# A change to a kernel

A Trainium2 kernel in raw Bass. Each change is traced through the code before it is run; then its result is given, and at the end why.

## The inputs

From the reference program:

~~~python
kernel_name = 'mk_adj_preln_d2_adj_256_a7e1ba'
~~~

The reference program's inputs, by name, type and shape:

~~~text
x: float32 [8, 2048, 256]
adj: int32 [2048, 2048]
L0_gnn_Wq: float32 [256, 256]
L0_gnn_bq: float32 [256]
L0_gnn_Wk: float32 [256, 256]
L0_gnn_bk: float32 [256]
L0_gnn_Wv: float32 [256, 256]
L0_gnn_bv: float32 [256]
L0_gnn_Wo: float32 [256, 256]
L0_gnn_bo: float32 [256]
L0_gnn_gamma: float32 [256]
L0_gnn_beta: float32 [256]
L1_gnn_W: float32 [256, 256]
L1_gnn_a: float32 [128]
~~~

## The kernel

This version passes the check below. Parts that the changes do not touch are left out, as marked.

~~~python
import math
import concourse.bass as bass
from concourse import mybir
from contextlib import ExitStack
ALU = mybir.AluOpType
ACT = mybir.ActivationFunctionType
AX_X = mybir.AxisListType.X
F32 = mybir.dt.float32
F16 = mybir.dt.float16
I32 = mybir.dt.int32
U8 = mybir.dt.uint8
RMAX = bass.bass_isa.ReduceOp.max
P = 128
IW = 512
# ... lines 15 to 17 left out
ALPHA = 0.2
# ... lines 19 to 23 left out
def layer0(nc, x, adjT, wqT, bq, wkT, bk, wvT, bv, woT, bo, gamma, beta, x1):
    B, N, F = x.shape
    NT = N // P
    KT = F // P
    D = F // 4
    PAIRS = F // (2 * D)
    IB = N // IW
    NCH = N // CHUNK
    JC = CHUNK // P
    assert PAIRS == KT == 2 and 2 * D == P and JC == 2 and NT % EBUF == 0
    LO, HI = math.exp(-CLIP), math.exp(CLIP)
    G_TR, G_V, G_QK, G_WO = KT * NT // 4, NT // 2, 2 * IB, NT // 2
    G_FIRST = G_TR + G_QK + G_V
    G_B = G_QK + G_TR + G_WO + G_QK + G_V
    T_IB, T_PR, T_B = NT, IB * NT, PAIRS * IB * NT
    C_IB, C_PR, C_B = NCH, IB * NCH, PAIRS * IB * NCH
    S_K, S_Q = 8 * 16, 4 * 16
    with ExitStack() as ctx_:
        def sb(name, shape, dt):
            return ctx_.enter_context(nc.sbuf_tensor(name, shape, dt))
        def sem(name):
            return ctx_.enter_context(nc.semaphore(name))
        mask = sb("a_mask", [P, NT, N], U8)
        h = sb("a_h", [P, NT, F], F32)
        xr = sb("a_xr", [P, NT, F], F32)
        o = sb("a_o", [P, NT, F], F32)
        hT = sb("a_hT", [P, KT, N], F32)
# ... lines 51 to 63 left out
        rz = sb("a_rz", [P, 2, IW], F32)
        ident = sb("a_ident", [P, P], F32)
        ones = sb("a_ones", [P, D], F32)
        half_neg = sb("a_half", [P, NT], F32)
        stats = sb("a_stats", [P, NT, 6], F32)
# ... lines 69 to 73 left out
        sc = ctx_.enter_context(nc.psum_tensor("a_sc", [P, 4, IW], F32))
        num = ctx_.enter_context(nc.psum_tensor("a_num", [P, 2, IW], F32))
        den = ctx_.enter_context(nc.psum_tensor("a_den", [P, 2, IW], F32))
        weights_in = sem("a_weights_in")
        adj_in = [sem("a_adj_in0"), sem("a_adj_in1")]
        mask_built = sem("a_mask_built")
        const_ready = sem("a_const_ready")
        x_in = sem("a_x_in")
        xr_in = sem("a_xr_in")
        x1_stored = sem("a_x1_stored")
        stats_made = sem("a_stats_made")
        waited = sem("a_waited")
        mv_ready = sem("a_mv_ready")
        pool_step = sem("a_pool_step")
        rstd_ready = sem("a_rstd_ready")
        shift_ready = sem("a_shift_ready")
# ... lines 90 to 100 left out
        p_ready = sem("a_p_ready")
        p_used = sem("a_p_used")
# ... lines 103 to 108 left out
        out_ready = sem("a_out_ready")
        block = ctx_.enter_context(nc.Block())
        def stage(t):
            return e[:, 2 * (t % 2):2 * (t % 2) + 2, :, :].rearrange("p a b n -> p (a b n)").bitcast(I32)
        def rows_of(dram, b):
            return dram[bass.ds(b, 1), :, :].rearrange("a (t p) f -> p (a t) f", p=P)
# ... lines 115 to 149 left out
            def batch(b, nxt):
                sp.dma_start(xr[:], rows_of(x, b)).then_inc(xr_in, 16)
                if nxt:
                    sp.dma_start(h[:], rows_of(x, b + 1)).then_inc(x_in, 16)
                stack(g_qk1(b))
                if nxt:
                    stack(g_qk_next(b))
                sp.wait_ge(out_ready, b + 1)
                sp.dma_start(rows_of(x1, b), o[:]).then_inc(x1_stored, 16)
# ... lines 159 to 179 left out
            def batch(b, nxt):
                if nxt:
                    make_rstd(2 * b + 1, mv_x, rstd_x)
                pool.wait_ge(o_ready, (b + 1) * NT)
                nc.gpsimd.tensor_tensor(o[:], o[:], spread(bo_r[:], NT), ALU.add).then_inc(bias_added, 1)
                nc.gpsimd.tensor_tensor(xr[:], xr[:], spread(beta_r[:], NT), ALU.add).then_inc(bias_added, 1)
                make_rstd(2 * b + (2 if nxt else 1), mv_o, rstd_o)
# ... lines 187 to 193 left out
            def make_h(t):
                nc.scalar.activation(h[:, t, :], h[:, t, :], ACT.Relu, bias=shift_x[:, t:t + 1],
                                     scale=rstd_x[:, t:t + 1]).then_inc(h_ready, 1)
# ... lines 197 to 236 left out
            def batch(b, nxt):
                attend(b, 0, nxt)
                high_halves(g_qk1(b), 1)
                act.wait_ge(x1_stored, 16 * b + 16)
                attend(b, 1, nxt)
                if nxt:
                    high_halves(g_qk_next(b), 0)
# ... lines 244 to 257 left out
            def stats_of(src, t):
                nc.vector.bn_stats(stats[:, t, :], src[:, t, :]).then_inc(stats_made, 1)
            def aggregate(k, mv):
                dve.wait_ge(stats_made, (k + 1) * NT)
                dve.sem_inc(waited, 1)
                for t in range(NT):
                    last = nc.vector.bn_aggr(mv[:, t, :], stats[:, t, :])
                last.then_inc(mv_ready, 1)
            def make_shift(k):
                dve.wait_ge(rstd_ready, k + 1)
                nc.vector.scalar_tensor_tensor(shift_x[:], mv_x[:, :, 0], -1.0, rstd_x[:], ALU.mult,
                                               ALU.mult).then_inc(shift_ready, 1)
# ... lines 270 to 287 left out
            def weigh(at, ib, jt):
                slot = e[:, jt % EBUF, :, :]
                dve.wait_ge(exp_ready, at + 1)
                nc.vector.scalar_tensor_tensor(slot, slot, HI, spread(mask[:, jt, bass.ds(ib * IW, IW)], 2),
                                               ALU.min, ALU.mult).then_inc(masked, 1)
                dve.wait_ge(masked, at + 1)
                nc.vector.tensor_scalar(slot, slot, LO, None, ALU.max).then_inc(p_ready, 1)
# ... lines 295 to 327 left out
            def finish(t):
                return nc.vector.scalar_tensor_tensor(o[:, t, :], o[:, t, :], rstd_o[:, t:t + 1], xr[:, t, :],
                                                      ALU.mult, ALU.add)
# ... lines 331 to 395 left out
        def _(pe):
            pe.wait_ge(const_ready, 2)
            pe.sem_inc(p_used, EBUF)
            def group(g):
                pe.wait_ge(group_free, g + 1)
# ... lines 401 to 427 left out
            def project_context(first):
                for g in range(G_WO):
# ... lines 430 to 435 left out
                    last.then_inc(group_ready, 1)
            def score(ib, jt):
# ... lines 438 to 443 left out
                last.then_inc(scores_ready, 1)
            def apply(at, done, jt, pr):
                c = (jt // JC) % 2
                if jt % JC == 0:
                    pe.wait_ge(chunk_free, done + 1)
                pe.wait_ge(p_ready, at + 1)
# ... lines 450 to 454 left out
                for hd in range(2):
                    last = nc.tensor.matmul(den[hd * D:(hd + 1) * D, c, :], ones[:],
                                            e[:, jt % EBUF, hd, :], start=first, stop=final)
                last.then_inc(p_used, 1)
            def attend(b, pr):
                t0, c0 = b * T_B + pr * T_PR, b * C_B + pr * C_PR
                pe.wait_ge(k_stacked, (b * PAIRS + pr + 1) * S_K)
                pe.wait_ge(q_stacked, (b * PAIRS + pr + 1) * S_Q)
                score(0, 0)
                score(0, 1)
                def block_of(ib, last):
                    for jt in range(NT):
                        at = t0 + ib * T_IB + jt
                        if jt + 2 < NT or not last:
                            pe.wait_ge(exp_ready, at + 1)
                            score(ib + (jt + 2) // NT, (jt + 2) % NT)
                        apply(at, c0 + ib * C_IB + jt // JC, jt, pr)
                with pe.Fori(0, IB - 1) as ib:
                    block_of(ib, False)
                block_of(IB - 1, True)
            def batch(b, nxt):
                pe.wait_ge(group_free, g_qk1(b) + 4)
                attend(b, 0)
                project_qk(g_qk1(b), 1)
                pe.wait_ge(group_free, g_qk1(b) + G_QK + 4)
                attend(b, 1)
                if nxt:
                    transpose_h(g_tr_next(b), (b + 1) * NT)
                pe.wait_ge(ctx_done, b + 1)
                project_context(g_wo(b, nxt))
                if nxt:
                    pe.wait_ge(group_free, g_tr_next(b) + G_TR + 4)
                    project_qk(g_qk_next(b), 0)
                    project_v(g_v_next(b))
            transpose_h(0, 0)
            pe.wait_ge(weights_in, 160)
            pe.wait_ge(group_free, G_TR + 4)
            project_qk(G_TR, 0)
            project_v(G_TR + G_QK)
# ... lines 494 to 526 stand in the diff
        neg = sb("b_neg", [P, 2 * TK, P], F32)
        wx = sb("b_wx", [P, KT, FX], F32)
        a_r = sb("b_a", [P, 2 * D], F32)
        wa = sb("b_wa", [P, HEADS, D], F32)
        ident = sb("b_ident", [P, P], F32)
        ones = sb("b_ones", [P, 32], F32)
        ones_h = sb("b_ones_h", [P, 1], F16)
        lone = sb("b_lone", [1, N], F32)
        mean_v = sb("b_mean_v", [1, F], F32)
# ... lines 536 to 542 stand in the diff
        rz = sb("b_rz", [P, TK, 2, 2], F32)
        stats = sb("b_stats", [P, NT, 6], F32)
        mv = sb("b_mv", [P, NT, 2], F32)
        var_eps, half_neg = sb("b_var", [P, NT], F32), sb("b_half", [P, NT], F32)
        rstd, shift = sb("b_rstd", [P, NT], F32), sb("b_shift", [P, NT], F32)
        num = ctx_.enter_context(nc.psum_tensor("b_num", [P, 2, 2, IW], F32))
        den = ctx_.enter_context(nc.psum_tensor("b_den", [P, 2, IW], F32))
        pj = ctx_.enter_context(nc.psum_tensor("b_pj", [P, 2, IW], F32))
        weights_in = sem("b_weights_in")
        adj_in = [sem("b_adj_in0"), sem("b_adj_in1")]
        mask_built = sem("b_mask_built")
        mask_h_used = sem("b_mask_h_used")
        lone_ready = sem("b_lone_ready")
        const_ready = sem("b_const_ready")
        pool_step = sem("b_pool_step")
# ... lines 558 to 566 stand in the diff
        h_ready = sem("b_h_ready")
        prep_ready = sem("b_prep_ready")
        prep_free = sem("b_prep_free")
        s_c_ready = sem("b_s_c_ready")
        dmax_ready = sem("b_dmax_ready")
# ... lines 572 to 578 stand in the diff
        r_ready = sem("b_r_ready")
        p_ready = sem("b_p_ready")
        p_used = sem("b_p_used")
        sums_copied = sem("b_sums_copied")
        end_ready = sem("b_end_ready")
        end_free = sem("b_end_free")
        neg_ready = sem("b_neg_ready")
        neg_exp = sem("b_neg_exp")
# ... lines 587 to 617 stand in the diff
            pool.memset(half_neg[:], -0.5).then_inc(pool_step, 1)
            pool.memset(ones[:], 1.0).then_inc(const_ready, 1)
            pool.memset(ones_h[:], 1.0).then_inc(const_ready, 1)
            pool.wait_ge(pool_step, 2)
            pool.affine_select(out=ident[:], in_=ident[:], compare_op=ALU.not_equal, fill=1.0, base=0,
                               pattern=[[-1, P]], channel_multiplier=1).then_inc(const_ready, 1)
            with pool.Fori(0, B) as b:
                pool.wait_ge(mv_ready, b + 1)
                pool.sem_inc(waited, 1)
                nc.gpsimd.tensor_scalar(var_eps[:], mv[:, :, 1], EPS, None, ALU.add).then_inc(pool_step, 1)
                pool.wait_ge(pool_step, b + 3)
                nc.gpsimd.tensor_tensor(rstd[:], var_eps[:], half_neg[:], ALU.pow).then_inc(rstd_ready, 1)
                pool.wait_ge(dmax_ready, b + 1)
                pool.sem_inc(waited, 1)
                nc.gpsimd.partition_all_reduce(top[:], dmax[:], P, RMAX).then_inc(top_ready, 1)
# ... lines 633 to 683 stand in the diff
                for part in range(2):
                    if n:
                        dve.wait_ge(wa_step, 2 * n)
                    nc.vector.tensor_tensor(wa[:], wx[:, kt, 0:F].rearrange("p (h d) -> p h d", h=HEADS),
                                            spread(a_r[:, part * D:(part + 1) * D], HEADS), ALU.mult).then_inc(wa_step, 1)
                    dve.wait_ge(wa_step, 2 * n + 1)
                    nc.vector.reduce_sum(wx[:, kt, F + part * HEADS:F + (part + 1) * HEADS], wa[:],
                                         axis=AX_X).then_inc(wa_step, 1)
# ... lines 692 to 833 stand in the diff
                            nc.tensor.matmul(num[k * D:(k + 1) * D, s, ib, :],
                                             mean_v[0:1, pr * P + k * D:pr * P + (k + 1) * D], alone,
                                             start=True, stop=False)
                    for ib in range(2):
                        alone = lone[0:1, rows + ib * IW:rows + (ib + 1) * IW]
                        for k in range(2):
                            c = 2 * k + ib
                            nc.tensor.matmul(den[c * 32:(c + 1) * 32, s, :], ones[0:1, :], alone,
# ... lines 842 to 852 stand in the diff
                                c = 2 * k + ib
                                last = nc.tensor.matmul(den[c * 32:(c + 1) * 32, s, :], g32[:, jt, 2 * pr + k, :],
# ... lines 855 to 863 stand in the diff
    from concourse import mybir as _mybir
    from concourse.bass_utils import run_bass_kernel_spmd as _run
    nc = _bacc.Bacc("TRN2", target_bir_lowering=False, num_devices=1)
    arrays = {}
    def put(name, a):
        a = _np.ascontiguousarray(a)
        arrays[name] = a
        return nc.dram_tensor(name, a.shape, _mybir.dt.from_np(a.dtype), kind="ExternalInput").ap()
    x = _np.asarray(inputs["x"])
    B, N, F = x.shape
    f32 = _mybir.dt.float32
    x_d = put("x", x)
    adjT = put("adjT", _np.asarray(inputs["adj"]).T)
    wT = {k: put(f"w{k}T", _np.asarray(inputs[f"L0_gnn_W{k}"]).T) for k in "qkvo"}
    bc = {k: put(f"b{k}", _np.asarray(inputs[f"L0_gnn_b{k}"]).reshape(F // P, P).T) for k in "qk"}
# ... lines 879 to 881 left out
    x1 = nc.dram_tensor("x1", (B, N, F), f32, kind="Internal").ap()
    s_rows = nc.dram_tensor("s_rows", (4 * N // P, P), f32, kind="Internal").ap()
    out = nc.dram_tensor("out", (B, N, F), f32, kind="ExternalOutput").ap()
    layer0(nc, x_d, adjT, wT["q"], bc["q"], wT["k"], bc["k"], wT["v"], br["v"], wT["o"], br["o"], gamma, beta, x1)
    layer1(nc, x1, adjT, w1, a1, s_rows, out)
    r = _run(nc, [arrays], core_ids=[0])
    return r.results[0]["out"]
~~~

## The check

Each version is built for the chip and then run in the instruction-level simulator with its race detector on. The run must end, and the outputs must be finite and agree with the reference within bounds. A version can fail by a data race, a semaphore race, a deadlock, NaN or inf, wrong values, a read of memory that it has not written, or a refusal by the build. The simulator fills memory that was never written with NaN and refuses most reads of bytes that still belong to an earlier tile.

## Change 1, to the kernel above

~~~diff
--- before.py
+++ after.py
@@ -494,33 +494,46 @@
             with pe.Fori(0, B - 1) as b:
                 batch(b, True)
             batch(B - 1, False)
-def layer1(nc, x1, adjT, w, a, s_rows_dram, out):
+def layer1(nc, x1, adjT, w, a, s_dram, out):
     B, N, F = x1.shape
     NT, KT, D = N // P, F // P, F // 4
     HEADS = F // D
     HW = 2 * IW
-    HALVES = N // HW
     FX = F + 2 * HEADS
-    NH = KT * HALVES
+    NH = KT * N // HW
+    TB = NH * NT
     PB = 4
     TK = IW // P
     G_TR, G_PJ = KT * NT // 4, NT
     G_PREP = G_TR + G_PJ + 2
-    G_END = 1 + HALVES
-    assert HALVES == 2 and KT == 2 and G_PREP % 2 == 0 and (NH * G_END) % 2 == 0
+    G_END = 3
+    ROWS, MEAN = G_PREP - 2, G_PREP - 1
+    assert NH == 4 and KT == 2 and NT == 16
+    behind = {t: [] for t in range(TB)}
+    for n in range(NH):
+        for k in range(G_END):
+            behind[n * NT + 2 + k].append(("end", n - 1, k))
+    for i, t in enumerate((31, 32, 33, 37)):
+        behind[t] += [("prep", 2 * i), ("prep", 2 * i + 1)]
+    for i in range(G_PJ // 2):
+        behind[38 + i] += [("prep", G_TR + 2 * i), ("prep", G_TR + 2 * i + 1)]
+    behind[49].append(("prep", ROWS))
+    behind[53].append(("prep", MEAN))
+    order = [g for t in range(TB) for g in behind[t]]
     with ExitStack() as ctx_:
         def sb(name, shape, dt):
             return ctx_.enter_context(nc.sbuf_tensor(name, shape, dt))
         def sem(name):
             return ctx_.enter_context(nc.semaphore(name))
         mask = sb("b_mask", [P, NT, N], U8)
-        xin = sb("b_x", [P, NT, F], F32)
-        h = sb("b_h", [P, NT, F], F32)
+        hv = sb("b_hv", [P, NT, F], F32)
+        u = sb("b_u", [P, NT, F], F32)
         hT = sb("b_hT", [P, KT, N], F32)
-        v = sb("b_v", [P, NT, FX], F32)
+        sd = sb("b_sd", [P, NT, 2 * HEADS], F32)
         g32 = sb("b_g32", [P, NT, HEADS, 32], F32)
         r = sb("b_r", [P, HEADS, N], F32)
         p = sb("b_p", [P, PB, 2, HW], F32)
+        xr = sb("b_xr", [P, 2, 2 * TK, P], F32)
         num_s = sb("b_num_s", [P, 2, 2, IW], F32)
         den_s = sb("b_den_s", [P, 2, IW], F32)
         y = sb("b_y", [P, 2 * TK, P], F32)
@@ -536,7 +549,7 @@
         s_c = sb("b_s_c", [P, HEADS, NT], F32)
         s_rows = sb("b_s_rows", [HEADS * NT, P], F32)
         g = sb("b_g", [P, HEADS, NT], F32)
-        q = sb("b_q", [P, HEADS, NT], F32)
+        q, q_next = sb("b_q", [P, HEADS, NT], F32), sb("b_q_next", [P, HEADS, NT], F32)
         dmax = sb("b_dmax", [P, HEADS], F32)
         top = sb("b_top", [P, HEADS], F32)
         top_g, top_q = sb("b_top_g", [P, HEADS], F32), sb("b_top_q", [P, HEADS], F32)
@@ -558,9 +571,10 @@
         wa_step = sem("b_wa_step")
         wx_ready = sem("b_wx_ready")
         x_in = sem("b_x_in")
-        out_stored = sem("b_out_stored")
+        xr_in = [sem("b_xr_in0"), sem("b_xr_in1")]
+        out_stored = [sem("b_out_stored0"), sem("b_out_stored1")]
+        stats_made = sem("b_stats_made")
         waited = sem("b_waited")
-        stats_made = sem("b_stats_made")
         mv_ready = sem("b_mv_ready")
         rstd_ready = sem("b_rstd_ready")
         shift_ready = sem("b_shift_ready")
@@ -572,7 +586,8 @@
         top_ready = sem("b_top_ready")
         tops_scaled = sem("b_tops_scaled")
         gq_ready = sem("b_gq_ready")
-        u_ready = sem("b_u_ready")
+        q_taken = sem("b_q_taken")
+        u_ready = [sem("b_u_ready0"), sem("b_u_ready1")]
         s_out = sem("b_s_out")
         s_in = [sem(f"b_s_in{i}") for i in range(HEADS)]
         relu_r = sem("b_relu_r")
@@ -587,31 +602,89 @@
         elu_step = sem("b_elu_step")
         out_ready = sem("b_out_ready")
         block = ctx_.enter_context(nc.Block())
+        def groups_of(first, nxt):
+            return [g for g in order if (nxt or g[0] == "end") and not (first and g[:2] == ("end", -1))]
+        def bank_of(first, nxt):
+            begin = G_PREP if first else G_PREP + len(groups_of(True, True))
+            assert len(groups_of(False, True)) % 2 == 0
+            return {g: (begin + i) % 2 for i, g in enumerate(groups_of(first, nxt))}
+        def last_banks():
+            used = G_PREP + len(groups_of(True, True)) + len(groups_of(False, False))
+            return [(used + k) % 2 for k in range(G_END)]
+        def batches(eng, batch):
+            batch(0, True, True)
+            with eng.Fori(1, B - 1) as b:
+                batch(b, False, True)
+            batch(B - 1, False, False)
         def stage(t):
             return p[:, t % 2, :, :].rearrange("p a n -> p (a n)").bitcast(I32)
         def stage_h(t):
             return p[:, 2 + t % 2, 0, :].bitcast(F16)
+        def rows_of(dram, b):
+            return dram[bass.ds(b, 1), :, :].rearrange("a (t p) f -> p (a t) f", p=P)
+        def part_of(dram, b, n):
+            rows = dram[bass.ds(b, 1), (n % 2) * HW:(n % 2 + 1) * HW, (n // 2) * P:(n // 2 + 1) * P]
+            return rows.rearrange("a (t p) f -> p (a t) f", p=P)
         @block.sync
         def _(sp):
+            sp.dma_start(hv[:], rows_of(x1, 0)).then_inc(x_in, 16)
             sp.dma_start(wx[:, :, 0:F], w.rearrange("(k p) n -> p k n", p=P)).then_inc(weights_in, 16)
             sp.dma_start(a_r[:], a.rearrange("(a n) -> a n", a=1).broadcast_to([P, 2 * D])).then_inc(weights_in, 16)
             for t in range(NT):
                 if t >= 2:
                     sp.wait_ge(mask_built, 2 * (t - 1))
                 sp.dma_start(stage(t), adjT[t * P:(t + 1) * P, :]).then_inc(adj_in[t % 2], 16)
-            sp.sem_inc(out_stored, 16)
-            with sp.Fori(0, B) as b:
-                sp.wait_ge(out_stored, 16 * b + 16)
-                sp.dma_start(xin[:], x1[bass.ds(b, 1), :, :].rearrange("a (t p) f -> p (a t) f", p=P)).then_inc(x_in, 16)
-                sp.wait_ge(prep_free, (b + 1) * G_PREP)
-                sp.dma_start(s_rows_dram, s_rows[:]).then_inc(s_out, 16)
+            def rows_out(b):
+                sp.wait_ge(prep_free, b * G_PREP + ROWS + 1)
+                sp.sem_inc(waited, 1)
+                sp.dma_start(s_dram, s_rows[:]).then_inc(s_out, 16)
                 sp.wait_ge(s_out, 16 * b + 16)
-                for hd in range(HEADS):
-                    row = s_rows_dram[hd * NT:(hd + 1) * NT, :].rearrange("(a t) p -> a (t p)", a=1)
+                sp.sem_inc(waited, 1)
+            def spread_s(b, heads):
+                for hd in heads:
+                    row = s_dram[hd * NT:(hd + 1) * NT, :].rearrange("(a t) p -> a (t p)", a=1)
                     sp.dma_start(r[:, hd, :], row.broadcast_to([P, N])).then_inc(s_in[hd], 16)
-                sp.wait_ge(out_ready, b + 1)
-                sp.dma_start(out[bass.ds(b, 1), :, :].rearrange("a (t p) f -> p (a t) f", p=P), xin[:]).then_inc(out_stored, 16)
-            sp.wait_ge(out_stored, 16 * (B + 1))
+            def load_part(b, n, first):
+                if not (first and n < 2):
+                    sp.wait_ge(out_stored[n % 2], 16 * (2 * b + n // 2))
+                    sp.sem_inc(waited, 1)
+                sp.dma_start(xr[:, n % 2, :, :], part_of(x1, b, n)).then_inc(xr_in[n % 2], 16)
+            def store_part(b, n):
+                sp.wait_ge(out_ready, b * NH + n + 1)
+                sp.sem_inc(waited, 1)
+                sp.dma_start(part_of(out, b, n), xr[:, n % 2, :, :]).then_inc(out_stored[n % 2], 16)
+            def batch(b, first, nxt):
+                load_part(b, 0, first)
+                if not first:
+                    sp.wait_ge(p_ready, b * TB)
+                    sp.sem_inc(waited, 1)
+                spread_s(b, (2, 3))
+                if nxt:
+                    sp.wait_ge(u_ready[1], b + 1)
+                    sp.sem_inc(waited, 1)
+                    sp.dma_start(hv[:], rows_of(x1, b + 1)).then_inc(x_in, 16)
+                if not first:
+                    store_part(b - 1, 3)
+                load_part(b, 1, first)
+                store_part(b, 0)
+                load_part(b, 2, first)
+                store_part(b, 1)
+                load_part(b, 3, first)
+                if nxt:
+                    for hd in (2, 3):
+                        sp.wait_ge(s_in[hd], 16 * b + 16)
+                        sp.sem_inc(waited, 1)
+                    rows_out(b + 1)
+                    sp.wait_ge(p_ready, b * TB + TB // 2)
+                    sp.sem_inc(waited, 1)
+                    spread_s(b + 1, (0, 1))
+                store_part(b, 2)
+            rows_out(0)
+            spread_s(0, (0, 1))
+            batches(sp, batch)
+            store_part(B - 1, 3)
+            for k in range(2):
+                sp.wait_ge(out_stored[k], 16 * B * NH // 2)
         @block.gpsimd
         def _(pool):
             pool.memset(ident[:], 0.0).then_inc(pool_step, 1)
@@ -633,51 +706,179 @@
         @block.scalar
         def _(act):
             nc.scalar.preload_act_table_set("natural_log_exp_and_others")
-            with act.Fori(0, B) as b:
+            def make_h(b):
                 act.wait_ge(shift_ready, b + 1)
                 for t in range(NT):
-                    nc.scalar.activation(h[:, t, :], xin[:, t, :], ACT.Relu, bias=shift[:, t:t + 1],
+                    nc.scalar.activation(hv[:, t, :], hv[:, t, :], ACT.Relu, bias=shift[:, t:t + 1],
                                          scale=rstd[:, t:t + 1]).then_inc(h_ready, 1)
-                for k in range(G_TR):
-                    act.wait_ge(prep_ready, b * G_PREP + k + 1)
-                    nc.scalar.activation(hT[:, k % KT, (k // KT) * IW:(k // KT + 1) * IW], pj[:, k % 2, :],
+            def move_group(b, k, bank):
+                act.wait_ge(prep_ready, b * G_PREP + k + 1)
+                if k < G_TR:
+                    nc.scalar.activation(hT[:, k % KT, (k // KT) * IW:(k // KT + 1) * IW], pj[:, bank, :],
                                          ACT.Copy).then_inc(prep_free, 1)
-                for t in range(G_PJ):
-                    act.wait_ge(prep_ready, b * G_PREP + G_TR + t + 1)
-                    nc.scalar.activation(v[:, t, :], pj[:, (G_TR + t) % 2, 0:FX], ACT.Copy).then_inc(prep_free, 1)
-                act.wait_ge(prep_ready, b * G_PREP + G_PREP - 1)
-                nc.scalar.activation(mean_v[:], pj[0:1, 0, 0:F], ACT.Copy, scale=1.0 / N).then_inc(prep_free, 1)
-                act.wait_ge(prep_ready, b * G_PREP + G_PREP)
-                nc.scalar.activation(s_rows[:], pj[0:HEADS * NT, 1, 0:P], ACT.Copy).then_inc(prep_free, 1)
+                elif k < G_TR + G_PJ:
+                    nc.scalar.activation(hv[:, k - G_TR, :], pj[:, bank, 0:F], ACT.Copy)
+                    nc.scalar.activation(sd[:, k - G_TR, :], pj[:, bank, F:FX], ACT.Copy).then_inc(prep_free, 1)
+                elif k == ROWS:
+                    nc.scalar.activation(s_rows[:], pj[0:HEADS * NT, bank, 0:P], ACT.Copy).then_inc(prep_free, 1)
+                else:
+                    nc.scalar.activation(mean_v[:], pj[0:1, bank, 0:F], ACT.Copy, scale=1.0 / N).then_inc(prep_free, 1)
+            def make_gq(b):
                 act.wait_ge(tops_scaled, b + 1)
                 for hd in range(HEADS):
-                    d = v[:, :, F + HEADS + hd]
+                    d = sd[:, :, HEADS + hd]
                     nc.scalar.activation(g[:, hd, :], d, ACT.Exp, bias=top_g[:, hd:hd + 1], scale=ALPHA)
-                    last = nc.scalar.activation(q[:, hd, :], d, ACT.Exp, bias=top_q[:, hd:hd + 1], scale=1.0 - ALPHA)
+                    last = nc.scalar.activation(q_next[:, hd, :], d, ACT.Exp, bias=top_q[:, hd:hd + 1],
+                                                scale=1.0 - ALPHA)
                 last.then_inc(gq_ready, 1)
-                for hd in range(HEADS):
+            def make_r(b, heads):
+                for hd in heads:
                     act.wait_ge(s_in[hd], 16 * b + 16)
                     nc.scalar.activation(r[:, hd, :], r[:, hd, :], ACT.Relu, bias=top[:, hd:hd + 1]).then_inc(relu_r, 1)
                     act.wait_ge(relu_r, b * HEADS + hd + 1)
                     nc.scalar.activation(r[:, hd, :], r[:, hd, :], ACT.Exp, scale=ALPHA - 1.0).then_inc(r_ready, 1)
-                for n in range(NH):
-                    act.wait_ge(p_used, PB + (b * NH + n + 1) * NT)
-                    nc.scalar.activation(den_s[:, n % 2, :], den[:, n % 2, :], ACT.Copy).then_inc(sums_copied, 1)
-                    nc.scalar.activation(num_s[:, n % 2, :, :], num[:, n % 2, :, :], ACT.Copy).then_inc(sums_copied, 1)
-                    act.wait_ge(neg_ready, b * NH + n + 1)
-                    nc.scalar.activation(neg[:], neg[:], ACT.Exp).then_inc(neg_exp, 1)
+            def copy_sums(b, n):
+                act.wait_ge(p_used, PB + (b * NH + n + 1) * NT)
+                nc.scalar.activation(den_s[:, n % 2, :], den[:, n % 2, :], ACT.Copy).then_inc(sums_copied, 1)
+                nc.scalar.activation(num_s[:, n % 2, :, :], num[:, n % 2, :, :], ACT.Copy).then_inc(sums_copied, 1)
+            def exp_neg(b, n):
+                act.wait_ge(neg_ready, b * NH + n + 1)
+                nc.scalar.activation(neg[:], neg[:], ACT.Exp).then_inc(neg_exp, 1)
+            def batch(b, first, nxt):
+                at = bank_of(first, nxt)
+                def move(k0, k1):
+                    if nxt:
+                        for k in range(k0, k1):
+                            move_group(b + 1, k, at[("prep", k)])
+                if not first:
+                    copy_sums(b - 1, 3)
+                make_r(b, (2, 3))
+                if not first:
+                    exp_neg(b - 1, 3)
+                copy_sums(b, 0)
+                exp_neg(b, 0)
+                if nxt:
+                    make_h(b + 1)
+                copy_sums(b, 1)
+                move(0, 6)
+                exp_neg(b, 1)
+                move(6, G_TR + G_PJ)
+                copy_sums(b, 2)
+                move(ROWS, ROWS + 1)
+                if nxt:
+                    make_gq(b + 1)
+                    move(MEAN, MEAN + 1)
+                exp_neg(b, 2)
+                if nxt:
+                    make_r(b + 1, (0, 1))
+            make_h(0)
+            for k in range(G_PREP):
+                move_group(0, k, k % 2)
+            make_gq(0)
+            make_r(0, (0, 1))
+            batches(act, batch)
+            copy_sums(B - 1, 3)
+            exp_neg(B - 1, 3)
         @block.vector
         def _(dve):
-            dve.wait_ge(const_ready, 2)
+            def stats_of(t):
+                nc.vector.bn_stats(stats[:, t, :], hv[:, t, :]).then_inc(stats_made, 1)
+            def aggregate(b):
+                dve.wait_ge(stats_made, (b + 1) * NT)
+                dve.sem_inc(waited, 1)
+                for t in range(NT):
+                    last = nc.vector.bn_aggr(mv[:, t, :], stats[:, t, :])
+                last.then_inc(mv_ready, 1)
+            def make_shift(b):
+                dve.wait_ge(rstd_ready, b + 1)
+                nc.vector.scalar_tensor_tensor(shift[:], mv[:, :, 0], -1.0, rstd[:], ALU.mult,
+                                               ALU.mult).then_inc(shift_ready, 1)
+            def take_s(b):
+                dve.wait_ge(prep_free, b * G_PREP + G_TR + G_PJ)
+                nc.vector.tensor_copy(s_c[:].rearrange("p h t -> p t h"), sd[:, :, 0:HEADS]).then_inc(s_c_ready, 1)
+                nc.vector.reduce_max(dmax[:], sd[:, :, HEADS:].rearrange("p t h -> p h t"),
+                                     axis=AX_X).then_inc(dmax_ready, 1)
+            def scale_top(b):
+                dve.wait_ge(top_ready, b + 1)
+                nc.vector.tensor_scalar(top_g[:], top[:], -ALPHA, None, ALU.mult)
+                nc.vector.tensor_scalar(top_q[:], top[:], ALPHA - 1.0, None, ALU.mult).then_inc(tops_scaled, 1)
+            def make_u(b, hd):
+                dve.wait_ge(gq_ready, b + 1)
+                cols = slice(hd * D, (hd + 1) * D)
+                gain = g[:, hd, :].rearrange("p (t z) -> p t z", z=1)
+                nc.vector.tensor_tensor(u[:, :, cols], hv[:, :, cols], gain.broadcast_to([P, NT, D]), ALU.mult)
+                last = nc.vector.tensor_copy(g32[:, :, hd, :], gain.broadcast_to([P, NT, 32]))
+                if hd % 2:
+                    last.then_inc(u_ready[hd // 2], 1)
+            def weigh(b, n, jt):
+                dve.wait_ge(p_used, b * TB + n * NT + jt + 1)
+                cols = slice((n % 2) * HW, (n % 2 + 1) * HW)
+                for k in range(2):
+                    hd = 2 * (n // 2) + k
+                    last = nc.vector.scalar_tensor_tensor(p[:, jt % PB, k, :], r[:, hd, cols], q[:, hd, jt:jt + 1],
+                                                          mask[:, jt, cols], ALU.max, ALU.mult)
+                last.then_inc(p_ready, 1)
+            def finish_sums(b, n, banks):
+                m = b * NH + n
+                dve.wait_ge(end_ready, m * G_END + 1)
+                sums = pj[:, banks[0], :].rearrange("p (k c z) -> p k c z", k=TK, c=4)[:, :, :, 0]
+                nc.vector.reciprocal(rz[:].rearrange("p k a c -> p k (a c)"), sums).then_inc(end_free, 1)
+                dve.wait_ge(end_free, m * G_END + 1)
+                for ib in range(2):
+                    dve.wait_ge(end_ready, m * G_END + 2 + ib)
+                    scale = rz[:, :, :, ib].rearrange("p k (a z) -> p k a z", z=1).broadcast_to([P, TK, 2, D])
+                    nc.vector.tensor_tensor(y[:, ib * TK:(ib + 1) * TK, :].rearrange("p k (a d) -> p k a d", a=2),
+                                            pj[:, banks[1 + ib], :].rearrange("p (k a d) -> p k a d", k=TK, a=2),
+                                            scale, ALU.mult).then_inc(end_free, 1)
+                dve.wait_ge(end_free, (m + 1) * G_END)
+                nc.vector.tensor_scalar(neg[:], y[:], 0.0, None, ALU.min).then_inc(neg_ready, 1)
+            def finish_elu(b, n):
+                m = b * NH + n
+                dve.wait_ge(neg_exp, m + 1)
+                nc.vector.scalar_tensor_tensor(y[:], y[:], 0.0, neg[:], ALU.max, ALU.add).then_inc(elu_step, 1)
+                dve.wait_ge(xr_in[n % 2], 16 * (2 * b + n // 2) + 16)
+                dve.wait_ge(elu_step, m + 1)
+                part = xr[:, n % 2, :, :]
+                nc.vector.scalar_tensor_tensor(part, y[:], -1.0, part, ALU.add, ALU.add).then_inc(out_ready, 1)
+            def batch(b, first, nxt):
+                at = bank_of(first, nxt)
+                if not first:
+                    dve.wait_ge(p_ready, b * TB)
+                nc.vector.tensor_copy(q[:], q_next[:]).then_inc(q_taken, 1)
+                dve.wait_ge(q_taken, b + 1)
+                for n in range(NH):
+                    if n % 2 == 0:
+                        dve.wait_ge(r_ready, b * HEADS + n + 2)
+                    for jt in range(NT):
+                        weigh(b, n, jt)
+                        i = n * NT + jt
+                        if i in (4, 5):
+                            make_u(b, i - 2)
+                        if jt == 6 and not (first and n == 0):
+                            bb, nn = (b, n - 1) if n else (b - 1, 3)
+                            finish_sums(bb, nn, [at[("end", n - 1, k)] for k in range(G_END)])
+                        if jt == 9 and not (first and n == 0):
+                            finish_elu(*((b, n - 1) if n else (b - 1, 3)))
+                        if nxt:
+                            if 10 <= i < 10 + NT:
+                                if i == 10:
+                                    dve.wait_ge(x_in, 16 * b + 32)
+                                stats_of(i - 10)
+                            if i == 26:
+                                aggregate(b + 1)
+                            if i == 28:
+                                make_shift(b + 1)
+                            if i == 49:
+                                take_s(b + 1)
+                            if i == 50:
+                                scale_top(b + 1)
+                            if i in (52, 53):
+                                make_u(b + 1, i - 52)
+            dve.wait_ge(x_in, 16)
             for t in range(NT):
-                dve.wait_ge(adj_in[t % 2], 16 * (t // 2 + 1))
-                nc.vector.tensor_scalar(mask[:, t, :], stage(t), 0.0, None, ALU.is_gt).then_inc(mask_built, 1)
-                if t >= 2:
-                    dve.wait_ge(mask_h_used, t - 1)
-                nc.vector.tensor_scalar(stage_h(t), stage(t), 0.0, None, ALU.is_gt).then_inc(mask_built, 1)
-            dve.wait_ge(mask_h_used, NT)
-            nc.vector.tensor_scalar(lone[:], num[0:1, :, :, :].rearrange("p a b n -> p (a b n)"), 0.0, None,
-                                    ALU.is_equal).then_inc(lone_ready, 1)
+                stats_of(t)
+            aggregate(0)
+            make_shift(0)
             dve.wait_ge(weights_in, 32)
             n = 0
             for kt in range(KT):
@@ -692,142 +893,77 @@
                     n += 1
             dve.wait_ge(wa_step, 2 * n)
             dve.sem_inc(wx_ready, 1)
-            dve.sem_inc(end_free, 2 * G_END)
-            def weigh(b, n, jt):
-                at = (b * NH + n) * NT + jt
-                dve.wait_ge(p_used, at + 1)
-                cols = slice((n % 2) * HW, (n % 2 + 1) * HW)
-                for k in range(2):
-                    hd = 2 * (n // 2) + k
-                    last = nc.vector.scalar_tensor_tensor(p[:, jt % PB, k, :], r[:, hd, cols], q[:, hd, jt:jt + 1],
-                                                          mask[:, jt, cols], ALU.max, ALU.mult)
-                last.then_inc(p_ready, 1)
-            def finish_sums(b, n):
-                m = b * NH + n
-                first = n * G_END
-                dve.wait_ge(end_ready, m * G_END + 1)
-                sums = pj[:, first % 2, :].rearrange("p (k c z) -> p k c z", k=TK, c=4)[:, :, :, 0]
-                nc.vector.reciprocal(rz[:].rearrange("p k a c -> p k (a c)"), sums).then_inc(end_free, 1)
-                dve.wait_ge(end_free, 2 * G_END + m * G_END + 1)
-                for ib in range(2):
-                    dve.wait_ge(end_ready, m * G_END + 2 + ib)
-                    scale = rz[:, :, :, ib].rearrange("p k (a z) -> p k a z", z=1).broadcast_to([P, TK, 2, D])
-                    nc.vector.tensor_tensor(y[:, ib * TK:(ib + 1) * TK, :].rearrange("p k (a d) -> p k a d", a=2),
-                                            pj[:, (first + 1 + ib) % 2, :].rearrange("p (k a d) -> p k a d", k=TK, a=2),
-                                            scale, ALU.mult).then_inc(end_free, 1)
-                dve.wait_ge(end_free, 2 * G_END + (m + 1) * G_END)
-                nc.vector.tensor_scalar(neg[:], y[:], 0.0, None, ALU.min).then_inc(neg_ready, 1)
-            def finish_elu(b, n):
-                m = b * NH + n
-                x_part = xin[:, (n % 2) * 2 * TK:(n % 2 + 1) * 2 * TK, (n // 2) * P:(n // 2 + 1) * P]
-                dve.wait_ge(neg_exp, m + 1)
-                nc.vector.scalar_tensor_tensor(y[:], y[:], 0.0, neg[:], ALU.max, ALU.add).then_inc(elu_step, 1)
-                dve.wait_ge(elu_step, 2 * m + 1)
-                nc.vector.scalar_tensor_tensor(x_part, y[:], -1.0, x_part, ALU.add, ALU.add).then_inc(elu_step, 1)
-            with dve.Fori(0, B) as b:
-                dve.wait_ge(x_in, 16 * b + 16)
-                for t in range(NT):
-                    nc.vector.bn_stats(stats[:, t, :], xin[:, t, :]).then_inc(stats_made, 1)
-                dve.wait_ge(stats_made, (b + 1) * NT)
-                dve.sem_inc(waited, 1)
-                for t in range(NT):
-                    last = nc.vector.bn_aggr(mv[:, t, :], stats[:, t, :])
-                last.then_inc(mv_ready, 1)
-                dve.wait_ge(rstd_ready, b + 1)
-                nc.vector.scalar_tensor_tensor(shift[:], mv[:, :, 0], -1.0, rstd[:], ALU.mult,
-                                               ALU.mult).then_inc(shift_ready, 1)
-                dve.wait_ge(prep_free, b * G_PREP + G_TR + G_PJ)
-                nc.vector.tensor_copy(s_c[:].rearrange("p h t -> p t h"), v[:, :, F:F + HEADS]).then_inc(s_c_ready, 1)
-                nc.vector.reduce_max(dmax[:], v[:, :, F + HEADS:FX].rearrange("p t h -> p h t"),
-                                     axis=AX_X).then_inc(dmax_ready, 1)
-                dve.wait_ge(top_ready, b + 1)
-                nc.vector.tensor_scalar(top_g[:], top[:], -ALPHA, None, ALU.mult)
-                nc.vector.tensor_scalar(top_q[:], top[:], ALPHA - 1.0, None, ALU.mult).then_inc(tops_scaled, 1)
-                dve.wait_ge(gq_ready, b + 1)
-                for hd in range(HEADS):
-                    cols = slice(hd * D, (hd + 1) * D)
-                    gain = g[:, hd, :].rearrange("p (t z) -> p t z", z=1)
-                    nc.vector.tensor_tensor(h[:, :, cols], v[:, :, cols], gain.broadcast_to([P, NT, D]), ALU.mult)
-                    last = nc.vector.tensor_copy(g32[:, :, hd, :], gain.broadcast_to([P, NT, 32]))
-                last.then_inc(u_ready, 1)
-                for n in range(NH):
-                    if n % 2 == 0:
-                        dve.wait_ge(r_ready, b * HEADS + n + 2)
-                    for jt in range(NT):
-                        weigh(b, n, jt)
-                        if n and jt == 4:
-                            finish_sums(b, n - 1)
-                        if n and jt == 8:
-                            finish_elu(b, n - 1)
-                finish_sums(b, NH - 1)
-                finish_elu(b, NH - 1)
-                dve.wait_ge(elu_step, 2 * NH * (b + 1))
-                dve.sem_inc(out_ready, 1)
+            dve.wait_ge(const_ready, 2)
+            for t in range(NT):
+                dve.wait_ge(adj_in[t % 2], 16 * (t // 2 + 1))
+                nc.vector.tensor_scalar(mask[:, t, :], stage(t), 0.0, None, ALU.is_gt).then_inc(mask_built, 1)
+                if t >= 2:
+                    dve.wait_ge(mask_h_used, t - 1)
+                nc.vector.tensor_scalar(stage_h(t), stage(t), 0.0, None, ALU.is_gt).then_inc(mask_built, 1)
+            dve.wait_ge(mask_h_used, NT)
+            nc.vector.tensor_scalar(lone[:], num[0:1, :, :, :].rearrange("p a b n -> p (a b n)"), 0.0, None,
+                                    ALU.is_equal).then_inc(lone_ready, 1)
+            take_s(0)
+            scale_top(0)
+            make_u(0, 0)
+            make_u(0, 1)
+            batches(dve, batch)
+            finish_sums(B - 1, 3, last_banks())
+            finish_elu(B - 1, 3)
         @block.tensor
         def _(pe):
-            pe.wait_ge(const_ready, 3)
-            for t in range(NT):
-                pe.wait_ge(mask_built, 2 * t + 2)
-                for k in range(N // IW):
-                    last = nc.tensor.matmul(num[0:1, k // 2, k % 2, :], ones_h[:], stage_h(t)[:, k * IW:(k + 1) * IW],
-                                            start=(t == 0), stop=(t == NT - 1))
-                last.then_inc(mask_h_used, 1)
-            pe.wait_ge(lone_ready, 1)
-            pe.wait_ge(wx_ready, 1)
-            pe.sem_inc(p_used, PB)
-            def group(b, k):
-                if k >= 2:
-                    pe.wait_ge(prep_free, b * G_PREP + k - 1)
-            def finish(b, n):
-                m = b * NH + n
-                for k in range(G_END):
-                    if k < 2:
-                        if n == 0:
-                            pe.wait_ge(prep_free, (b + 1) * G_PREP)
-                        else:
-                            pe.wait_ge(end_free, 2 * G_END + (m - 1) * G_END + k + 2)
-                    else:
-                        pe.wait_ge(end_free, 2 * G_END + m * G_END + k - 1)
-                    if k < 2:
-                        pe.wait_ge(sums_copied, 2 * m + 1 + k)
-                    src = den_s[:, n % 2, :] if k == 0 else num_s[:, n % 2, k - 1, :]
-                    for i in range(TK):
-                        last = nc.tensor.transpose(pj[:, (n * G_END + k) % 2, i * P:(i + 1) * P],
-                                                   src[:, i * P:(i + 1) * P], ident[:])
-                    last.then_inc(end_ready, 1)
-            with pe.Fori(0, B) as b:
-                pe.wait_ge(end_free, 2 * G_END + b * NH * G_END)
-                for k in range(G_TR):
-                    group(b, k)
+            def prepare(b, k, bank):
+                if k < G_TR:
                     pe.wait_ge(h_ready, b * NT + 4 * (k // KT) + 4)
                     for i in range(4):
                         t = 4 * (k // KT) + i
-                        last = nc.tensor.transpose(pj[:, k % 2, i * P:(i + 1) * P],
-                                                   h[:, t, (k % KT) * P:(k % KT + 1) * P], ident[:])
-                    last.then_inc(prep_ready, 1)
-                pe.wait_ge(prep_free, b * G_PREP + G_TR)
-                for t in range(G_PJ):
-                    group(b, G_TR + t)
+                        last = nc.tensor.transpose(pj[:, bank, i * P:(i + 1) * P],
+                                                   hv[:, t, (k % KT) * P:(k % KT + 1) * P], ident[:])
+                elif k < G_TR + G_PJ:
+                    t = k - G_TR
+                    if t == 0:
+                        pe.wait_ge(prep_free, b * G_PREP + G_TR)
                     for kt in range(KT):
-                        last = nc.tensor.matmul(pj[:, (G_TR + t) % 2, 0:FX], hT[:, kt, t * P:(t + 1) * P],
-                                                wx[:, kt, :], start=(kt == 0), stop=(kt == KT - 1))
-                    last.then_inc(prep_ready, 1)
-                pe.wait_ge(prep_free, b * G_PREP + G_TR + G_PJ)
-                for t in range(NT):
-                    last = nc.tensor.matmul(pj[0:1, 0, 0:F], ones[:, 0:1], v[:, t, 0:F],
-                                            start=(t == 0), stop=(t == NT - 1))
+                        last = nc.tensor.matmul(pj[:, bank, 0:FX], hT[:, kt, t * P:(t + 1) * P], wx[:, kt, :],
+                                                start=(kt == 0), stop=(kt == KT - 1))
+                elif k == ROWS:
+                    pe.wait_ge(s_c_ready, b + 1)
+                    pe.sem_inc(waited, 1)
+                    last = nc.tensor.transpose(pj[0:HEADS * NT, bank, 0:P], s_c[:].rearrange("p h t -> p (h t)"),
+                                               ident[:])
+                else:
+                    for t in range(NT):
+                        last = nc.tensor.matmul(pj[0:1, bank, 0:F], ones[:, 0:1], hv[:, t, :],
+                                                start=(t == 0), stop=(t == NT - 1))
                 last.then_inc(prep_ready, 1)
-                pe.wait_ge(s_c_ready, b + 1)
-                pe.sem_inc(waited, 1)
-                nc.tensor.transpose(pj[0:HEADS * NT, 1, 0:P], s_c[:].rearrange("p h t -> p (h t)"),
-                                    ident[:]).then_inc(prep_ready, 1)
-                pe.wait_ge(prep_free, (b + 1) * G_PREP)
-                pe.wait_ge(u_ready, b + 1)
+            def finish(b, n, k, bank):
+                pe.wait_ge(sums_copied, 2 * (b * NH + n) + min(k, 1) + 1)
+                src = den_s[:, n % 2, :] if k == 0 else num_s[:, n % 2, k - 1, :]
+                for i in range(TK):
+                    last = nc.tensor.transpose(pj[:, bank, i * P:(i + 1) * P], src[:, i * P:(i + 1) * P], ident[:])
+                last.then_inc(end_ready, 1)
+            def released(b, group):
+                if group[0] == "prep":
+                    return prep_free, (b + 1) * G_PREP + group[1] + 1
+                return end_free, (b * NH + group[1]) * G_END + group[2] + 1
+            def batch(b, first, nxt):
+                groups, at = groups_of(first, nxt), bank_of(first, nxt)
+                if first:
+                    before = [(prep_free, ROWS + 1), (prep_free, MEAN + 1)]
+                else:
+                    before = [released(b - 1, g_) for g_ in order[-2:]]
+                frees = before + [released(b, g_) for g_ in groups]
+                done = 0
                 for n in range(NH):
                     s, pr = n % 2, n // 2
+                    m = b * NH + n
                     rows = (n % 2) * HW
-                    if n >= 2:
-                        pe.wait_ge(sums_copied, 2 * (b * NH + n - 1))
+                    if not (first and n < 2):
+                        pe.wait_ge(sums_copied, 2 * (m - 1))
+                    if n % 2 == 0:
+                        if n == 0:
+                            pe.wait_ge(prep_free, (b + 1) * G_PREP)
+                        pe.wait_ge(u_ready[pr], b + 1)
                     for ib in range(2):
                         alone = lone[0:1, rows + ib * IW:rows + (ib + 1) * IW]
                         for k in range(2):
@@ -842,11 +978,11 @@
                                              start=True, stop=False)
                     for jt in range(NT):
                         end = jt == NT - 1
-                        pe.wait_ge(p_ready, (b * NH + n) * NT + jt + 1)
+                        pe.wait_ge(p_ready, b * TB + n * NT + jt + 1)
                         for ib in range(2):
                             for k in range(2):
                                 nc.tensor.matmul(num[k * D:(k + 1) * D, s, ib, :],
-                                                 h[:, jt, pr * P + k * D:pr * P + (k + 1) * D],
+                                                 u[:, jt, pr * P + k * D:pr * P + (k + 1) * D],
                                                  p[:, jt % PB, k, ib * IW:(ib + 1) * IW], start=False, stop=end)
                         for ib in range(2):
                             for k in range(2):
@@ -855,9 +991,43 @@
                                                         p[:, jt % PB, k, ib * IW:(ib + 1) * IW],
                                                         start=False, stop=end)
                         last.then_inc(p_used, 1)
-                        if n and jt == 2:
-                            finish(b, n - 1)
-                finish(b, NH - 1)
+                        for g_ in behind[n * NT + jt]:
+                            if g_ not in at:
+                                continue
+                            pe.wait_ge(*frees[done])
+                            done += 1
+                            if g_[0] == "prep":
+                                prepare(b + 1, g_[1], at[g_])
+                            else:
+                                bb, nn = (b, g_[1]) if g_[1] >= 0 else (b - 1, 3)
+                                finish(bb, nn, g_[2], at[g_])
+            pe.wait_ge(const_ready, 3)
+            for k in range(G_TR):
+                if k >= 2:
+                    pe.wait_ge(prep_free, k - 1)
+                prepare(0, k, k % 2)
+            for t in range(NT):
+                pe.wait_ge(mask_built, 2 * t + 2)
+                for k in range(N // IW):
+                    last = nc.tensor.matmul(num[0:1, k // 2, k % 2, :], ones_h[:], stage_h(t)[:, k * IW:(k + 1) * IW],
+                                            start=(t == 0), stop=(t == NT - 1))
+                last.then_inc(mask_h_used, 1)
+                if t == 0:
+                    pe.wait_ge(wx_ready, 1)
+                pe.wait_ge(prep_free, G_TR + t - 1)
+                prepare(0, G_TR + t, (G_TR + t) % 2)
+            for k in (ROWS, MEAN):
+                pe.wait_ge(prep_free, k - 1)
+                prepare(0, k, k % 2)
+            pe.wait_ge(lone_ready, 1)
+            pe.sem_inc(p_used, PB)
+            batches(pe, batch)
+            for k in range(G_END):
+                if k == 0:
+                    pe.wait_ge(end_free, (B * NH - 1) * G_END)
+                if k == 2:
+                    pe.wait_ge(end_free, (B * NH - 1) * G_END + 1)
+                finish(B - 1, 3, k, last_banks()[k])
 def kernel(**inputs):
     import numpy as _np
     import concourse.bacc as _bacc
~~~

### Trace

1. Hunks, in order.
   - Header: one schedule `behind`/`order` for the `pj` groups. `hv` replaces `xin`/`h`/`v`; new `u`, `sd`, `xr`.
   - Tensors and semaphores: `q_next`; `xr_in[2]`, `out_stored[2]`, `u_ready[2]`, `q_taken`.
   - Helpers: `groups_of`, `bank_of`, `last_banks`, `batches`, `part_of`.
   - sync: x loaded into `hv`, residual and output by quarters through `xr`, `s_dram` split by heads.
   - scalar and vector: batch b+1 prepared inside batch b.
   - tensor: prep and end groups interleaved behind `apply`s, `pj` banks alternating.

2. Sizes. NT=16 gives N=2048; F=256, D=64, FX=264, NH=4, TB=64, G_TR=8, G_PREP=26, ROWS=24, MEAN=25. Large tensors per partition: mask 32768, `hv`+`u`+`hT` 49152, `g32` 8192, `r` 32768, `p` 32768, `xr` 8192, `num_s` 8192, `den_s`/`y`/`neg` 12288, `lone` 8192. The printed remainder is under 9 KiB, total near 201000 bytes. The Trainium skill's SBUF page puts usable space near 208 KiB (212992), so it fits. PSUM: 4+2+2 banks = 8.

3. Do `pj` banks alternate across batch edges? Prologue k%2 ends with ROWS in bank 0 and MEAN in bank 1. The first batch has 9 end + 26 prep = 35 groups from number 26, so its last takes bank 0. A middle batch begins at 61 (bank 1) and has 38 groups, an even count, so parity holds round the loop. The last batch begins at 61 with 12 groups; `last_banks` uses 73, giving 1, 0, 1. Alternation is unbroken.

4. Does each group wait for the group two before? `frees = before + ...` with `done` gives that. First batch: end(0,0) waits `prep_free` 25, end(0,1) waits 26, end(0,2) waits `end_free` 1. Middle batch: `order[-2:]` is end(2,2) and MEAN, released at ((b-1)*4+2)*3+3 and b*26+26, both right. The tail waits (4B-1)*3, then one more. Every bank reader is finished before a PE write.

5. Can the interleaving hang? At t=31, PE needs `h_ready`; DVE gave `shift_ready` at i=28, and ACT's `make_h` comes before `copy_sums(b,1)`. `move(0,6)` sits after that copy, which needs apply 31, already issued. At t=36, end(1,2) waits for the reciprocal at DVE i=38; weigh 38 needs applies 0..34, already there. At t=37, prep 6 and 7 wait for the two multiplies in that same `finish_sums`; ACT then does `exp_neg(b,1)` before moves 6 onward, matching.
   At the late end, t=49 ROWS waits `s_c_ready` from i=49. end(2,0..2) follow at 50..52 and need `copy_sums(b,2)`, which precedes the ROWS move. end(2,2) waits on the reciprocal at i=54; weigh 54 needs applies through 50. Before that, `make_u` at i=52 needs `gq_ready`, which needs ROWS moved and `tops_scaled` from i=50. MEAN at 53 waits for end(2,1), released at i=54; ACT moves MEAN before `exp_neg(b,2)`, which DVE wants only at i=57. No cycle.

6. Batch start: end(-1,0) at t=2 needs `copy_sums(b-1,3)`, ACT's first act. Then `make_r(b,(2,3))` needs the heads 2,3 rows; sync sends them after `p_ready` b*64 and `load_part(b,0)`, whose store of part 2 was issued at the end of batch b-1. `exp_neg(b-1,3)` feeds DVE i=9. Sync sends the next x after `u_ready[1]` (i=5), before blocking on `store_part(b-1,3)`. It completes.

7. Is `hv` overwritten too early? Its lives are x, relu, then v. Projection 0 waits all eight transposes freed (`prep_free` +8), so ACT's v writes follow every transpose read. MEAN follows ROWS, whose `s_c_ready` came after `take_s` waited for 24 frees, so all v tiles exist. The DMA of x(b+1) waits `u_ready[1]` b+1, raised after weigh i=5, which needed `p_used` from applies of batch b. Those PE instructions come after MEAN(b), and the skill's TensorE page says matmuls complete in program order. The reuse is closed. DVE reads x only after `x_in` 16*b+32; ACT's in-place relu waits `shift_ready`.

8. `u` and `g32` have one slot. Heads 0,1 for b+1 are written at i=52,53; weigh 52 waited for applies through 48, past n=1. Heads 2,3 are written at i=4,5; weigh 4 waited for apply 0 of batch b, past the last batch's n=3. PE waits `u_ready[0]` at n=0 and `u_ready[1]` at n=2.

9. `q`: the copy follows `p_ready` b*64, so old scalar reads are over; `q_taken` covers the same-engine read afterwards. ACT rewrites `q_next` only after `tops_scaled` at i=50. `g` was last read at i=5.
   `top`: `make_r(b,(2,3))` reads it before `r_ready` 4b+4, waited at i=32; Pool rewrites it after `dmax_ready` at i=49.
   `mean_v`: n=3's seed matmuls precede the MEAN group on PE. `rstd` and `mv` change only after the chain through `prep_free` and `rstd_ready`.

10. `r` and `s_dram`. Heads 0,1 are overwritten after `p_ready` b*64+32; heads 2,3 after b*64. `rows_out(b+1)` waits `s_in[2]` and `s_in[3]`. Are the heads 0,1 reads of `s_dram` finished? ACT waited on their `s_in` in `make_r(b,(0,1))` before producing the `prep_free` (b+1)*26+25 that `rows_out` needs, so they are.

11. `xr`: loads wait `out_stored[n%2]` 16*(2b+n//2): 0, 0, 1, 1 prior stores at b=0, exact. Only one DMA per semaphore is in flight, which avoids the shared-semaphore hazard in the skill's DMA page. `finish_elu(b-1,3)` waits `xr_in[1]` 32b, supplied by part 3 in batch b-1. Final waits are 32B each, matching 2B stores per slot. `elu_step` now rises once per part, matching m+1.

12. Prologue. DVE does stats and shift, then wx, then masks; PE does transposes, then mask matmul t and projection t with `prep_free` 7+t. `wx_ready` is raised before any mask is built. `take_s(0)` follows `lone`, which needs all 16 mask matmuls; PE waits `s_c_ready` only after those. `p_used` is preset after `lone_ready`, so `stage` bytes in `p` and `num` are free.

13. Slot reuse of `num`: `sums_copied` 2*(m-1) covers m-2. ACT's `num_s` rewrite follows `p_used` of n, later than the transposes of n-2. `neg` and `y` pass through `neg_exp` and `end_free`.

14. Nothing found remains open. The riskiest new access is the x(b+1) load over `hv`, closed by `sp.wait_ge(u_ready[1], b + 1)` together with weigh's `p_used` wait. The forecast is a pass.

Verdict before the run: it passes the check (chance of passing: 87 in 100).

### Result

The version passed the check.

## Why change 1 passed

A near version failed with a data race:

~~~text
RaceCondition: Single-core race (core 0)
WRITE(b_q) without proper synchronization with prior op READ(b_q) which is DVE instruction #4467, but this WRITE is only synchronized with DVE instructions through #4466.
Prior Instruction I-7026 : DVE TensorScalarPtr wait:S[b_p_used]>=61 out=[dt.float32@b_p_set:[[8192, 128], [1, 1024]]] in=[dt.float32@b_r_set+5120:[[8192, 128], [1, 1024]], dt.float32@b_q_set+44:[[64, 128], [1, 1]], dt.uint8@b_mask_set+25600:[[32768, 128], [1, 1024]]] op0=AluOpType.max reverse0=False op1=AluOpType.mult reverse1=False apply_transpose=False is_tensor_scalar_addr=False is_scalar_tensor_tensor=True is_tensor_tensor_scan=False negate_second_output=False 
[cut]
~~~

From that version to this one:

~~~diff
--- before.py
+++ after.py
@@ -637,6 +637,8 @@
             def rows_out(b):
                 sp.wait_ge(prep_free, b * G_PREP + ROWS + 1)
+                sp.sem_inc(waited, 1)
                 sp.dma_start(s_dram, s_rows[:]).then_inc(s_out, 16)
                 sp.wait_ge(s_out, 16 * b + 16)
+                sp.sem_inc(waited, 1)
             def spread_s(b, heads):
                 for hd in heads:
@@ -646,7 +648,9 @@
                 if not (first and n < 2):
                     sp.wait_ge(out_stored[n % 2], 16 * (2 * b + n // 2))
+                    sp.sem_inc(waited, 1)
                 sp.dma_start(xr[:, n % 2, :, :], part_of(x1, b, n)).then_inc(xr_in[n % 2], 16)
             def store_part(b, n):
                 sp.wait_ge(out_ready, b * NH + n + 1)
+                sp.sem_inc(waited, 1)
                 sp.dma_start(part_of(out, b, n), xr[:, n % 2, :, :]).then_inc(out_stored[n % 2], 16)
             def batch(b, first, nxt):
@@ -654,7 +658,9 @@
                 if not first:
                     sp.wait_ge(p_ready, b * TB)
+                    sp.sem_inc(waited, 1)
                 spread_s(b, (2, 3))
                 if nxt:
                     sp.wait_ge(u_ready[1], b + 1)
+                    sp.sem_inc(waited, 1)
                     sp.dma_start(hv[:], rows_of(x1, b + 1)).then_inc(x_in, 16)
                 if not first:
@@ -668,6 +674,8 @@
                     for hd in (2, 3):
                         sp.wait_ge(s_in[hd], 16 * b + 16)
+                        sp.sem_inc(waited, 1)
                     rows_out(b + 1)
                     sp.wait_ge(p_ready, b * TB + TB // 2)
+                    sp.sem_inc(waited, 1)
                     spread_s(b + 1, (0, 1))
                 store_part(b, 2)
@@ -835,4 +843,6 @@
             def batch(b, first, nxt):
                 at = bank_of(first, nxt)
+                if not first:
+                    dve.wait_ge(p_ready, b * TB)
                 nc.vector.tensor_copy(q[:], q_next[:]).then_inc(q_taken, 1)
                 dve.wait_ge(q_taken, b + 1)
~~~

The easiest place to break was the new `nc.vector.tensor_copy(q[:], q_next[:])` at the start of each batch after the first, since `weigh` of the previous batch reads `q` as a per-partition scalar.

The near version's message gives `b_p_used` >= 61, `q` offset 44, `r` offset 5120 and mask offset 25600. These decode to batch 0, n=3, jt=12, head 2: weigh 60, first of its two instructions. The last weigh, 63, waits `p_used` >= 64. With the preset of `PB` = 4, that proves only 60 applies, hence weighs 0 to 59. The reads of weighs 60 to 63 had no completion wait before the copy, which fits "only synchronized with DVE instructions through #4466".

The added `dve.wait_ge(p_ready, b * TB)` demands 64 for b=1. Each weigh raises `p_ready` on its last instruction, so weigh 63 is complete. `q_taken` then orders the new reads after the copy.

The rule comes from the message: program order on DVE does not count as ordering a write after an earlier read. The skill's VectorE page measures missing same-engine waits only for read after write, so the harm of this write after read on a chip is not run. The added `sem_inc(waited, 1)` lines also differ, but the message does not name them.

The trace in hindsight. Step 9 decided it: "the copy follows `p_ready` b*64, so old scalar reads are over" is exactly the line that the near version lacked, and the count holds (64 for b=1, against 60 weighs proven by `p_used` alone). Step 14 ranked the reload of `hv` as riskiest; that chain also holds, since weigh 5 proves applies 0 and 1 of batch b, which follow the MEAN group. The pass agrees with the bank alternation of step 3 and the absence of a cycle in steps 5 and 6. The trace did not discuss the `waited` increments on the sync engine, and no printed run isolates them.

To carry over. When a software-pipelined kernel overwrites a single-slot scalar operand at a batch edge, count which of the last readers the existing waits prove complete: a ring wait that lags by `PB` slots leaves the last `PB` readers uncovered, even on the same engine.
